# A change to a kernel

A Trainium2 kernel in raw Bass. Each change is traced through the code before it is run; then its result is given, and at the end why.

## The inputs

From the reference program:

~~~python
kernel_name = 'mk_sandwich_d1_jaxref_r8_a56e11'
_drawn_inputs = setup_inputs
def setup_inputs(seed: int=0):
    np.random.seed(seed)
    _w = jnp.asarray
    def _L0_attn_setup():
        import jax, jax.numpy as jnp
        import numpy as np
        DIM = 128
        BATCH = 4
        SEQ = 512
        key = jax.random.key(seed)
        ks = jax.random.split(key, 5)
        s = 1.0 / np.sqrt(DIM)
        x = jax.random.normal(ks[0], (BATCH, SEQ, DIM), dtype=jnp.float32)
        W_in = jax.random.uniform(ks[1], (DIM, DIM), jnp.float32, -s, s)
        b_in = jax.random.uniform(ks[2], (DIM,), jnp.float32, -s, s)
        W_out = jax.random.uniform(ks[3], (DIM, DIM), jnp.float32, -s, s)
        b_out = jax.random.uniform(ks[4], (DIM,), jnp.float32, -s, s)
        decay = jnp.float32(0.25)
        mix = jnp.float32(0.5)
        return {'x': x, 'W_in': W_in, 'b_in': b_in, 'W_out': W_out, 'b_out': b_out, 'decay': decay, 'mix': mix}
    _L0_attn_in = _L0_attn_setup()
    def _L0_ffn_setup():
        import jax, jax.numpy as jnp
        import numpy as np
        E = 8
        TOPK = 2
        D = 128
        F = 512
        B, S = (2, 64)
        def _gmm(x, W, expert_onehot):
            return jnp.einsum('te,td,edf->tf', expert_onehot, x, W)
        key = jax.random.key(seed)
        k1, k2, k3, k4, k5 = jax.random.split(key, 5)
        scale_d = 1.0 / np.sqrt(D)
        scale_f = 1.0 / np.sqrt(F)
        return {'inputs': jax.random.normal(k1, (B, S, D), jnp.float32), 'gate_kernel': jax.random.normal(k2, (D, E), jnp.float32) * scale_d, 'w0': jax.random.normal(k3, (E, D, F), jnp.float32) * scale_d, 'w1': jax.random.normal(k4, (E, D, F), jnp.float32) * scale_d, 'wo': jax.random.normal(k5, (E, F, D), jnp.float32) * scale_f}
    _L0_ffn_in = _L0_ffn_setup()
    _d = {'L0_attn_x': _L0_attn_in['x'], 'L0_attn_W_in': _L0_attn_in['W_in'], 'L0_attn_b_in': _L0_attn_in['b_in'], 'L0_attn_W_out': _L0_attn_in['W_out'], 'L0_attn_b_out': _L0_attn_in['b_out'], 'L0_attn_decay': _L0_attn_in['decay'], 'L0_attn_mix': _L0_attn_in['mix'], 'L0_ffn_gate_kernel': _L0_ffn_in['gate_kernel'], 'L0_ffn_w0': _L0_ffn_in['w0'], 'L0_ffn_w1': _L0_ffn_in['w1'], 'L0_ffn_wo': _L0_ffn_in['wo']}
    _x0 = _d['L0_attn_x']
    _d['L0_attn_x'] = jax.random.normal(jax.random.fold_in(jax.random.key(seed), 1), (8, 512, 128), dtype=_x0.dtype)
    del _x0
    return _d
def setup_inputs(seed=0):
    import zlib
    import numpy as np
    out = dict(_drawn_inputs(seed))
    spreads = {}
    factors = {}
    for name, (base, spread) in spreads.items():
        noise = np.random.default_rng([zlib.crc32(name.encode()), seed]).standard_normal(out[name].shape)
        drawn = base * np.exp(spread * noise) if base else spread * noise
        out[name] = jnp.asarray(drawn.astype(out[name].dtype))
    for name, factor in factors.items():
        out[name] = (out[name] * factor).astype(out[name].dtype)
    return out
~~~

## The kernel

This version passes the check below. Parts that the changes do not touch are left out, as marked.

~~~python
from contextlib import ExitStack
import concourse.bass as bass
from concourse import mybir
F32 = mybir.dt.float32
F32R = mybir.dt.float32r
BF16 = mybir.dt.bfloat16
I32 = mybir.dt.int32
U32 = mybir.dt.uint32
ALU = mybir.AluOpType
ACT = mybir.ActivationFunctionType
AX = mybir.AxisListType
P = 128
B, S, D = 8, 512, 128
E, F, K = 8, 512, 2
T = B * S
G = S // P
FC = F // P
EPS = 1e-5
REGION = T + P
ROW = D + 3
TILES = T * K // P + E - 1
SPARE = TILES - T * K // P
NO_PAIR = 2 * K * T
WCOLS = E * F
W_CHUNKS = WCOLS // D
BIAS_ROWS = 96
STEP = 8
# ... lines 28 to 34 stand in the diff
ROWS = 3
REST = 4
# ... lines 37 to 44 stand in the diff
    with ctx:
        def sb(name, shape, dt=F32):
            return ctx.enter_context(nc.sbuf_tensor("sb_" + name, shape, dt))
        def sem(name):
            return ctx.enter_context(nc.semaphore(name))
        def pair(name, shape, dt=F32):
# ... lines 51 to 54 left out
        w_raw = sb("w_raw", [P, 3 * WCOLS])
# ... lines 56 to 69 left out
        ones_f = sb("ones_f", [P, P])
# ... lines 71 to 81 left out
        tile_f = sb("tile_f", [P, LAST_TILES])
# ... lines 83 to 93 left out
        early = sb("early", [P, 12 * S])
# ... lines 95 to 103 left out
        onehot = pair("onehot", [P, K, G, E], BF16)
        taken = pair("taken", [P, G + 1, E], BF16)
        rank_f = pair("rank_f", [P, G, E])
        place4 = pair("place4_", [P, K, G, E])
        place = [sb(f"place{n}", [P, K, G], I32) for n in range(ROWS)]
# ... lines 109 to 126 stand in the diff
        tile_row_i = sb("tile_row_i", [P, TILES], I32)
        pad_start_i = sb("pad_start_i", [P, E], I32)
        taken_rows = sb("taken_rows", [P, RING, ROW])
        y_rows = [sb(f"y_rows{n}", [P, D]) for n in range(Y_SLOTS)]
# ... lines 131 to 133 left out
        y_pair = pair("y_pair", [P, PAIRS], I32)
        x_hi, x_lo = pair("x_hi", [P, P], F32R), pair("x_lo", [P, P], F32R)
        gatedT = pair("gatedT", [P, F])
# ... lines 137 to 152 stand in the diff
        bank = [ctx.enter_context(nc.psum_tensor(f"bank{n}", [P, 512], F32)) for n in range(8)]
        p_xeT, p_l1, p_l2, p_gatedT = bank[:4]
# ... lines 155 to 158 left out
        def p_second(b):
            return bank[5] if b == 1 else bank[7]
        def before_in(bank_of, b):
            return max([n for n in range(b) if bank_of(n) is bank_of(b)], default=-1)
        s_x = [sem(f"x_in{n}") for n in range(5)]
        s_small, s_bias_in = sem("small_in"), sem("bias_in")
        s_w_in = [sem("w0_in"), sem("w1_in"), sem("wo_in")]
        s_w_hi, s_w0_lo, s_w1_lo = sem("w_hi"), sem("w0_lo"), sem("w1_lo")
        s_pool_const, s_pool_step, s_const = sem("pool_const"), sem("pool_step"), sem("const")
        s_wT_ps, s_wT = sem("wT_ps"), sem("wT")
        s_apart = sem("waited_apart")
# ... lines 170 to 173 left out
        a = {n: sem("a_" + n) for n in names_a.split()}
        s_sent = [sem(f"rows_sent{n}") for n in range(ROWS)]
        rest = {n: sem("rest_" + n) for n in "stats mv sd rs nm".split()}
        s_spare, s_pads = sem("spare_rows"), sem("pads")
        s_b, s_table = sem("table_step"), sem("table")
        names_c = ("xeT_ps x_hi x_lo l1_ps l2_ps silu gated gatedT_ps gatedT y_ps y not_first y_pair "
                   "tanh signed y_weight")
# ... lines 181 to 189 stand in the diff
                eng.wait_ge(s, value)
        def wait_apart(eng, s, value):
            eng.wait_ge(s, value).then_inc(s_apart, 1)
        def sent_by(b):
            return 16 * K * G * (b // ROWS + 1)
        def tiles_of_phase(p):
            first = STEP * (p - 1)
            return range(first, first + STEP if p < PHASES else TILES)
# ... lines 198 to 206 left out
        def sums(n):
            return half_of_pairs(n // G, 0)[:, n % G, :]
# ... lines 209 to 213 left out
        def is_batch(b):
            return 0 <= b < B
        block = ctx.enter_context(nc.Block())
        @block.sync
        def _(sp):
            tokens = x_in.rearrange("b (j p) d -> p (b j) d", p=P)
            def load_x(n, first, end):
                sp.dma_start(x[:, first * G:end * G],
                             tokens[:, first * G:end * G]).then_inc(s_x[n], 16)
# ... lines 223 to 228 left out
            sp.dma_start(b_rows[:], b_out_in.rearrange("(o n) -> o n", o=1).broadcast_to(
                [BIAS_ROWS, D])).then_inc(s_bias_in, 16)
            load_x(1, 1, 2)
            load_x(2, 2, 3)
            sp.wait_ge(s_small, 16 * 6)
# ... lines 234 to 244 left out
            for p in range(1, PHASES + 1):
                if p == PHASES:
                    sp.wait_ge(a["count"], B)
# ... lines 248 to 252 left out
                sp.wait_ge(s_table, p)
                for b in range(max(0, p - ROWS + 1), p + 1):
                    sp.wait_ge(s_sent[b % ROWS], sent_by(b))
                if p == PHASES:
                    sp.wait_ge(s_pads, 16 * E)
                    sp.wait_ge(s_spare, 16 * SPARE)
                for t in tiles_of_phase(p):
                    wait(sp, c["y_pair"], (t - RING) // PAIRS + 1)
                    load_tile(t)
# ... lines 262 to 284 stand in the diff
            pool.memset(before_b[:], 1.0)
            pool.memset(ones_f[:], 1.0)
# ... lines 287 to 303 left out
            def late_power(k, late, b, mv, sd, rs):
                pool.wait_ge(a[f"mv{k}"], b + 1)
                pool.tensor_tensor(sd[:], mv[:, :, 1], eps[:].broadcast_to([P, G]),
                                   ALU.add).then_inc(a[f"late{k}"], 1)
# ... lines 308 to 343 left out
            def one_over_sd(g, first, end):
                pool.wait_ge(d["mv"], end)
                pool.tensor_tensor(
                    sd4[:, first * G:end * G], mv4[:, first * G:end * G, 1],
                    eps[:].broadcast_to([P, (end - first) * G]), ALU.add).then_inc(d["sd"], 1)
                pool.wait_ge(d["sd"], g + 1)
                pool.tensor_tensor(
                    rs4[:, first * G:end * G], sd4[:, first * G:end * G],
                    minus_half[:].broadcast_to([P, (end - first) * G]),
                    ALU.pow).then_inc(d["rs"], 1)
# ... lines 354 to 360 stand in the diff
                subtract_hi(pool, first, size // 2)
                subtract_hi(pool, first + size // 2, size // 2).then_inc(s_w0_lo, 1)
            for b in (0, 1):
                for n in range(K * G):
                    send_row(b, n)
# ... lines 366 to 382 stand in the diff
                act.dma_start(to[:], of.rearrange("(o n) -> o n", o=1).broadcast_to(
                    [P, 1])).then_inc(s_small, 16)
# ... lines 385 to 389 left out
            def root(k, b, mv, sd):
                act.wait_ge(a[f"mv{k}"], b + 1)
                act.activation(sd[b % 2][:], mv[b % 2][:, :, 1], ACT.Sqrt,
                               bias=eps[:]).then_inc(a[f"sd{k}"], 1)
            def rest_root():
                act.wait_ge(rest["mv"], 1)
                act.activation(rest_sd[:], rest_mv[:, :, 1], ACT.Sqrt,
                               bias=eps[:]).then_inc(rest["sd"], 1)
            def normalise1(b, first, end):
                rs, nm, at = rs1[b % 2], nm1[b % 2], 0
                if b >= REST:
                    rs, nm, at = rest_rs, rest_nm, (b - REST) * G
                if first == 0 and b < REST:
                    act.wait_ge(a["nm1"], b + 1)
                elif first == 0:
                    act.wait_ge(rest["nm"], 1)
                for j in range(first, end):
                    last = act.activation(xn1[b % 2][:, j, :], x_tile(b, j), ACT.Identity,
                                          scale=rs[:, at + j:at + j + 1],
                                          bias=nm[:, at + j:at + j + 1])
                if end == G:
                    last.then_inc(a["xn1"], 1)
            def shift(b):
# ... lines 413 to 415 left out
                act.activation(shifted[b % 2][:, 1:S], p_first(b)[:, 0:S - 1], ACT.Copy,
                               scale=one_minus_mix[:]).then_inc(a["shifted"], 1)
            def relu(b):
                act.wait_ge(a["hidden_ps"], b + 1)
                act.activation(hidden[b % 2], p_first(b)[:], ACT.Relu,
                               bias=b_in[:]).then_inc(a["hidden"], 1)
            def normalise3(b, first, end):
                n, to = b % 2, row[b % ROWS]
# ... lines 424 to 428 left out
                for j in range(first, end):
                    last = act.activation(to[:, j, 0:D], x_tile(b, j), ACT.Identity,
                                          scale=rs3[n][:, j:j + 1], bias=nm3[n][:, j:j + 1])
# ... lines 432 to 481 left out
            def take_y(t):
                if is_tile(t):
# ... lines 484 to 488 left out
                    act.activation(y_rows[t % Y_SLOTS][:], p_y[t % 2][:, 0:D], ACT.Copy,
                                   scale=y_weight[group % 2][:, t % PAIRS:t % PAIRS + 1]
                                   ).then_inc(c["y"], 1)
            def tanh_of_gaps(t):
                if not is_tile(t) or (t % PAIRS != PAIRS - 1 and t != TILES - 1):
                    return
                first, group = t - t % PAIRS, t // PAIRS
# ... lines 496 to 509 stand in the diff
            shift(0)
            root(1, 1, mv1, sd1)
# ... lines 512 to 546 left out
            for k, s, t in slots():
# ... lines 548 to 550 left out
                a_slot(k, s, 0)
                gate_curve(t - 1)
# ... lines 553 to 562 stand in the diff
            dve.memset(minus_half[:], -0.5)
            for n in range(2):
# ... lines 565 to 571 stand in the diff
                dve.wait_ge(s_pool_const, 1)
                dve.tensor_copy(expert_f[:], expert_i[:])
                dve.tensor_scalar(region_f[:], expert_i[:], float(REGION), None, ALU.mult)
# ... lines 575 to 577 left out
                dve.tensor_scalar(one_minus_mix[:], mix[:], -1.0, 1.0, ALU.mult,
                                  ALU.add).then_inc(s_const, 1)
# ... lines 580 to 584 left out
                dve.tensor_copy(w_outT[:], p_wT[:, D:2 * D]).then_inc(s_wT, 1)
            def split_bias():
# ... lines 587 to 589 left out
                dve.tensor_tensor(b_rest, b_rows[:], b_part[0][:],
                                  ALU.subtract).then_inc(s_const, 1)
# ... lines 592 to 594 left out
                dve.tensor_tensor(b_rest2, b_rest, b_part[1][:],
                                  ALU.subtract).then_inc(s_const, 1)
# ... lines 597 to 671 left out
            def add_nm2(b):
                if b == 0:
                    dve.wait_ge(a["nm2"], B)
                    dve.wait_ge(a["xn2"], B)
                dve.tensor_tensor(x[:, b * G:(b + 1) * G], x[:, b * G:(b + 1) * G],
                                  nm2[:, b * G:(b + 1) * G, None].broadcast_to([P, G, D]),
                                  ALU.add).then_inc(d["x1"], 1)
# ... lines 679 to 701 left out
            def choose(b):
# ... lines 703 to 707 left out
                dve.tensor_tensor(
                    onehot[n][:].rearrange("p k j e -> p (k j) e"),
                    expert_f[:, None, :].broadcast_to([P, K * G, E]),
                    choice_f[n][:].rearrange("p k j -> p (k j)")[:, :, None].broadcast_to(
                        [P, K * G, E]), ALU.is_equal).then_inc(a["onehot"], 1)
                dve.tensor_copy(row[b % ROWS][:, :, D + 1], choice_f[n][:, 0, :])
                dve.wait_ge(a["onehot"], b + 1)
                dve.tensor_tensor(taken[n][:, 0:G, :], onehot[n][:, 0], onehot[n][:, 1],
                                  ALU.add).then_inc(a["taken"], 1)
                dve.wait_ge(a["taken"], b + 1)
                with nc.allow_low_precision("whole numbers up to 32"):
                    dve.tensor_reduce(taken[1 - n][:, G, :],
                                      taken[n][:].rearrange("p j e -> p e j"), axis=AX.X,
                                      op=ALU.add).then_inc(a["total"], 1)
            def put(b):
                n = b % 2
                dve.wait_ge(a["rank_ps"], b + 1)
                dve.tensor_tensor(rank_f[n][:],
# ... lines 726 to 732 stand in the diff
                    dve.tensor_tensor(pad_start_i[:], p_second(b)[:, G * E:(G + 1) * E],
                                      region_f[:], ALU.add)
                dve.tensor_scalar(count_i[n][:], p_second(b)[:, G * E:(G + 1) * E],
                                  float(P - 1 if b == B - 1 else 0), None,
                                  ALU.add).then_inc(a["count"], 1)
# ... lines 738 to 743 left out
                with nc.allow_low_precision("whole numbers below 2 ** 24"):
                    dve.tensor_reduce(place[b % ROWS][:], place4[n][:], axis=AX.X,
                                      op=ALU.add).then_inc(a["place"], 1)
            steps = [0]
            def signal(ins):
                steps[0] += 1
                ins.then_inc(s_b, 1)
                return steps[0]
            done = {}
            def full_tiles(p):
                dve.wait_ge(a["count"], p + 1)
                done["tiles"] = signal(dve.tensor_scalar(
                    tiles_i[:], count_i[p % 2][:], P.bit_length() - 1, None,
                    ALU.arith_shift_right))
                dve.wait_ge(s_b, done["tiles"])
# ... lines 759 to 779 stand in the diff
                done["expert"] = signal(dve.tensor_reduce(
# ... lines 781 to 787 stand in the diff
                done["skipped"] = signal(dve.tensor_reduce(skipped[:, 0:n], past_skip[:, 0:n, 0:E],
                                                           axis=AX.X, op=ALU.add))
                dve.tensor_scalar(tile_chunk_i[:, tiles.start:tiles.stop],
                                  tile_expert[:, tiles.start:tiles.stop], float(E - 1),
                                  float(FC), ALU.min, ALU.mult)
            def rows_of_tiles(p):
                n, tiles = len(tiles_of_phase(p)), tiles_of_phase(p)
                dve.wait_ge(s_b, done["skipped"])
                dve.scalar_tensor_tensor(
                    out=tile_row_i[:, tiles.start:tiles.stop], in0=tile_f[:, 0:n],
# ... lines 798 to 870 stand in the diff
                    if n % 2 == 0:
                        dve.wait_ge(s_w_hi, W_SPLITS // 2 + n // 2 + 1)
                    last = subtract_hi(dve, start + n % 2 * size // 2, size // 2)
                if end == W_SPLITS:
                    last.then_inc(s_w1_lo, 1)
# ... lines 876 to 895 stand in the diff
                        put(2)
                    if table:
                        full_tiles(p)
                elif s == 0 and k == 0:
# ... lines 900 to 963 left out
            def pairs_of_tiles(t):
# ... lines 965 to 968 left out
                for old in range(first - 2 * PAIRS, first - PAIRS):
                    wait(dve, s_y_sent[old % Y_SLOTS], 16 * (old // Y_SLOTS + 1))
# ... lines 971 to 974 left out
                dve.tensor_tensor(y_pair[group % 2][:, 0:n], not_first[:, 0:n],
                                  taken_rows[:, ring:ring + n, D],
                                  ALU.add).then_inc(c["y_pair"], 1)
                dve.wait_ge(c["tanh"], group + 1)
                dve.scalar_tensor_tensor(
                    out=signed[:, 0:n], in0=not_first[:, 0:n], scalar=-0.5,
                    in1=tanh_gap[group % 2][:, 0:n], op0=ALU.add,
                    op1=ALU.mult).then_inc(c["signed"], 1)
                dve.wait_ge(c["signed"], group + 1)
                dve.tensor_scalar(y_weight[group % 2][:, 0:n], signed[:, 0:n], 0.5, None,
                                  ALU.add).then_inc(c["y_weight"], 1)
            def sum_pairs(g, b):
                dve.wait_ge(s_pairs_in[g], 16)
                dve.tensor_tensor(half_of_pairs(b, 0), half_of_pairs(b, 0), half_of_pairs(b, 1),
                                  ALU.add).then_inc(d["m"], 1)
            def stats_of(b):
                dve.wait_ge(d["m"], b + 1)
                for n in range(b * G, (b + 1) * G):
                    last = dve.bn_stats(stats4[:, n, :], sums(n))
                last.then_inc(d["stats"], 1)
            def aggregate(b):
                dve.wait_ge(d["stats"], b + 1)
# ... lines 997 to 1030 stand in the diff
            def start2(b):
                sums2(b)
# ... lines 1033 to 1089 left out
            for k, s, t in slots():
                rest_part(t)
                if k in ROUNDS:
                    a_slot(k, s, 0)
                times_gate_curve(t - 1)
# ... lines 1095 to 1139 stand in the diff
            pe.wait_ge(s_small, 16 * 6)
            pe.transpose(p_wT[:, 0:D], w_in, ident[:])
            pe.transpose(p_wT[:, D:2 * D], w_out, ident[:]).then_inc(s_wT_ps, 1)
            def turn1(b):
                pe.wait_ge(a["xn1"], b + 1)
                wait(pe, a["x1"], before_in(p_first, b) + 1)
# ... lines 1146 to 1167 left out
            def turn2(b):
                pe.wait_ge(a["xn2"], b + 1)
                wait(pe, a["count"], before_in(p_second, b) + 1)
# ... lines 1171 to 1319 left out
~~~

## The check

Each version is built for the chip and then run in the instruction-level simulator with its race detector on. The run must end, and the outputs must be finite and agree with the reference within bounds. A version can fail by a data race, a semaphore race, a deadlock, NaN or inf, wrong values, a read of memory that it has not written, or a refusal by the build. The simulator fills memory that was never written with NaN and refuses most reads of bytes that still belong to an earlier tile. The race detector takes semaphore waits and drains, with what follows from them, as order. Queue order serves between TensorE's matmuls and transposes, except in the row-tile case below; on another engine it does not order a compute instruction's write after an earlier compute instruction's read, whatever the distance. It also counts as data races, when nothing orders them, two engines on one PSUM bank and 32-partition quadrant, reads included; two matmuls from different row tiles of one tiling mode into one bank and quadrant; and two Pool instructions in which different Q7 cores both read or both write the same 16 partitions, the cores being counted from each operand's start partition. A wait on an engine's compute instruction covers its earlier compute instructions. Most reads of SBUF or PSUM bytes last written under another tensor's name are refused, padding included.

## Change 1, to the kernel above

~~~diff
--- before.py
+++ after.py
@@ -28,7 +28,9 @@
 PHASES = B - 1
 FULL_TILES = STEP * (PHASES - 1)
 LAST_TILES = TILES - FULL_TILES
-OLD_TILES = FULL_TILES + STEP + E - 1
+OLD5_TILES = FULL_TILES + STEP
+OLD6_TILES = FULL_TILES + STEP + E - 1
+CLASSES = 3
 ROUNDS = range(PHASES - 1)
 RING = 16
 Y_SLOTS = 4
@@ -37,8 +39,9 @@
 PAIRS = 4
 ROOT2, ROOT3 = 3, 3
 W_SPLITS = 8
-HERE, NORMED_HERE = 5, 6
-GROUPS = ((0, 1), (1, 3), (3, 5), (5, 7), (7, 8))
+LOADS = ((0, 2), (2, 4), (4, 6), (6, 7), (7, 8))
+ROOTS = ((0, 2), (2, 4), (4, 7), (7, 8))
+ADDED, NORMED = 2, 5
 def sandwich_kernel(nc, x_in, w_in_in, b_in_in, w_out_in, b_out_in, decay_in, mix_in,
                     gate_in, w0_in, w1_in, wo_in, out):
     ctx = ExitStack()
@@ -109,18 +112,18 @@
         count_i = pair("count_i", [P, E], I32)
         tiles_i = sb("tiles_i", [P, E], I32)
         full = sb("full", [P, E])
-        count6_i = sb("count6_i", [P, E], I32)
-        first17, last16, skip16 = (sb(n, [P, w]) for n, w in (
-            ("first17", 2 * E + 1), ("last16", 2 * E), ("skip16", 2 * E)))
-        avail16, ends16 = (sb(n, [P, 2 * E]) for n in ("avail16", "ends16"))
-        second_class = sb("second_class", [P, LAST_TILES])
+        count5_i, count6_i = (sb(n, [P, E], I32) for n in ("count5_i", "count6_i"))
+        firsts = sb("firsts", [P, CLASSES * E + 1])
+        lasts, skip, avail = (sb(n, [P, CLASSES * E]) for n in ("lasts", "skip", "avail"))
+        class_of = sb("class_of", [P, CLASSES - 1, LAST_TILES])
         used = sb("used", [P, E + 1])
-        avail = sb("avail", [P, E])
-        ends = sb("ends", [P, E + 1])
-        clipped = sb("clipped", [P, E + 1])
-        take = sb("take", [P, E])
-        skip = sb("skip", [P, E])
-        past, past_skip = (sb(n, [P, LAST_TILES, 2 * E]) for n in ("past", "past_skip"))
+        ends = sb("ends", [P, CLASSES * E + 1])
+        clipped = sb("clipped", [P, 2 * E + 1])
+        take = sb("take", [P, 2 * E])
+        past, past_skip = (sb(n, [P, STEP, 2 * E]) for n in ("past", "past_skip"))
+        last_past, last_past_skip = (
+            early[:, n * S:n * S + LAST_TILES * CLASSES * E].rearrange(
+                "p (t e) -> p t e", t=LAST_TILES) for n in (4, 6))
         skipped = sb("skipped", [P, LAST_TILES])
         tile_expert = sb("tile_expert", [P, TILES])
         tile_chunk_i = sb("tile_chunk_i", [P, TILES], I32)
@@ -137,16 +140,12 @@
         silu = [w_raw[:, n * F:(n + 1) * F] for n in (0, 1)]
         gated = [w_raw[:, n * F:(n + 1) * F] for n in (2, 3)]
         pair_cols = G * K * D
-        pairs_in = [w_raw[:, 4 * F + n * pair_cols:4 * F + (n + 1) * pair_cols] for n in range(5)]
-        pairs_in += [early[:, n * pair_cols:(n + 1) * pair_cols] for n in range(2)]
-        pairs_in += [w_raw[:, 4 * F + 5 * pair_cols:4 * F + 6 * pair_cols]]
         def pairs_of(first, end):
-            if first in (5, 6):
-                return early[:, (first - 5) * pair_cols:(end - 5) * pair_cols]
-            at = 4 * F + min(first, 5) * pair_cols
-            return w_raw[:, at:at + (end - first) * pair_cols]
+            if first >= 6:
+                return early[:, (first - 6) * pair_cols:(end - 6) * pair_cols]
+            return w_raw[:, 4 * F + first * pair_cols:4 * F + end * pair_cols]
         def half_of_pairs(b, k):
-            return pairs_in[b].rearrange("p (j k d) -> p j k d", k=K, d=D)[:, :, k, :]
+            return pairs_of(b, b + 1).rearrange("p (j k d) -> p j k d", k=K, d=D)[:, :, k, :]
         stats4 = sb("stats4", [P, B * G, 6])
         mv4 = sb("mv4", [P, B * G, 2])
         sd4, rs4, nm4 = (sb(n, [P, B * G]) for n in ("sd4", "rs4", "nm4"))
@@ -181,9 +180,9 @@
         c = {n: sem("c_" + n) for n in names_c.split()}
         s_rows_in = [sem(f"tile_in{n}") for n in range(RING)]
         s_y_sent = [sem(f"y_sent{n}") for n in range(Y_SLOTS)]
-        names_d = "out_end m stats mv sd rs nm normed normed_here normed_end out x1"
+        names_d = "m stats mv sd rs nm centred normed added here x1"
         d = {n: sem("d_" + n) for n in names_d.split()}
-        s_pairs_in = [sem(f"pairs_in{n}") for n in range(len(GROUPS))]
+        s_pairs_in = [sem(f"pairs_in{n}") for n in range(len(LOADS))]
         s_out = sem("out_written")
         def wait(eng, s, value):
             if value > 0:
@@ -262,23 +261,30 @@
             def wait_sent(tiles):
                 for n in range(Y_SLOTS):
                     sp.wait_ge(s_y_sent[n], 16 * len(range(n, tiles, Y_SLOTS)))
-            wait_sent(OLD_TILES)
             pairs = pair_rows[:].rearrange("(b p n) d -> p b (n d)", b=B, p=P)
-            for g, (first, end) in enumerate(GROUPS):
-                if end == B:
+            for g, (first, end) in enumerate(LOADS):
+                if g == 0:
+                    wait_sent(OLD5_TILES)
+                elif end == B - 1:
+                    wait_sent(OLD6_TILES)
+                elif end == B:
                     wait_sent(TILES)
                 sp.dma_start(pairs_of(first, end).rearrange("p (b n) -> p b n", b=end - first),
                              pairs[:, first:end]).then_inc(s_pairs_in[g], 16)
-            results = out.rearrange("b (j p) d -> p b j d", p=P)
-            for g, (first, end) in enumerate(GROUPS):
-                if end <= HERE:
-                    sp.wait_ge(d["out"], end)
-                else:
-                    sp.wait_ge(d["out_end"], end - HERE)
-                sp.dma_start(results[:, first:end],
-                             x[:, first * G:end * G].rearrange("p (b j) d -> p b j d", j=G)
-                             ).then_inc(s_out, 16)
-            sp.wait_ge(s_out, 16 * len(GROUPS))
+            results = out.rearrange("b (j p) d -> p (b j) d", p=P)
+            def store(first, end):
+                sp.dma_start(results[:, first:end], x[:, first:end]).then_inc(s_out, 16)
+            sp.wait_ge(d["here"], 2)
+            store(ADDED * G, 4 * G)
+            sp.wait_ge(d["added"], ADDED)
+            store(0, ADDED * G)
+            sp.wait_ge(d["here"], 5)
+            store(4 * G, 7 * G)
+            sp.wait_ge(d["here"], 6)
+            store(7 * G, 7 * G + 2)
+            sp.wait_ge(d["here"], 7)
+            store(7 * G + 2, 8 * G)
+            sp.wait_ge(s_out, 16 * 5)
         @block.gpsimd
         def _(pool):
             pool.memset(ident[:], 0.0)
@@ -354,7 +360,7 @@
             def add_normed(b):
                 pool.wait_ge(d["normed"], b + 1)
                 pool.tensor_tensor(x[:, b * G:(b + 1) * G], x[:, b * G:(b + 1) * G],
-                                   half_of_pairs(b, 0), ALU.add).then_inc(d["out"], 1)
+                                   half_of_pairs(b, 0), ALU.add).then_inc(d["added"], 1)
             for n in range(W_SPLITS // 2):
                 pool.wait_ge(s_w_hi, n + 1)
                 first, size = w_split(n)
@@ -366,17 +372,15 @@
             for k, s, t in slots():
                 a_slot(k, s)
                 send_y(t - 4)
-                if t == OLD_TILES + 7:
-                    one_over_sd(0, *GROUPS[0])
-            one_over_sd(1, *GROUPS[1])
-            add_normed(0)
-            one_over_sd(2, *GROUPS[2])
+                if t == OLD5_TILES + 9:
+                    one_over_sd(0, *ROOTS[0])
+                elif t == OLD5_TILES + 13:
+                    one_over_sd(1, *ROOTS[1])
+                elif t == OLD5_TILES + 14:
+                    add_normed(0)
+            one_over_sd(2, *ROOTS[2])
             add_normed(1)
-            add_normed(2)
-            one_over_sd(3, *GROUPS[3])
-            add_normed(3)
-            one_over_sd(4, *GROUPS[4])
-            add_normed(4)
+            one_over_sd(3, *ROOTS[3])
         @block.scalar
         def _(act):
             for to, of in ((decay, decay_in), (mix, mix_in)):
@@ -496,14 +500,12 @@
                 n, ring = t + 1 - first, first % RING
                 act.activation(tanh_gap[group % 2][:, 0:n], taken_rows[:, ring:ring + n, D + 2],
                                ACT.Tanh, scale=0.5).then_inc(c["tanh"], 1)
-            def normalise4(g, b):
-                act.wait_ge(d["nm"], g + 1)
-                for n in range(b * G, (b + 1) * G):
-                    last = act.activation(sums(n), sums(n), ACT.Identity,
-                                          scale=rs4[:, n:n + 1], bias=nm4[:, n:n + 1])
-                    if b == B - 1:
-                        last.then_inc(d["normed_end"], 1)
-                if b < B - 1:
+            def normalise4(g, n):
+                if n % G == 0:
+                    act.wait_ge(d["nm"], g + 1)
+                last = act.activation(sums(n), sums(n), ACT.Identity, scale=rs4[:, n:n + 1],
+                                      bias=nm4[:, n:n + 1])
+                if n % G == G - 1:
                     last.then_inc(d["normed"], 1)
             root(1, 0, mv1, sd1)
             normalise1(0, 0, G)
@@ -553,10 +555,11 @@
                 a_slot(k, s, 1)
                 gated_turned(t - 2)
                 a_slot(k, s, 2)
-            for g, (first, end) in enumerate(GROUPS):
-                for b in range(first, end):
-                    if b != NORMED_HERE:
-                        normalise4(g, b)
+                if OLD5_TILES + 11 <= t < OLD5_TILES + 17:
+                    normalise4(0, t - OLD5_TILES - 11)
+            for g, (first, end) in enumerate(ROOTS):
+                for n in range(max(first * G, 6), min(end, NORMED) * G):
+                    normalise4(g, n)
         @block.vector
         def _(dve):
             dve.memset(eps[:], EPS)
@@ -565,7 +568,7 @@
                 dve.memset(shifted[n][:, 0:1], 0.0)
             dve.memset(b_parts[:], 0.0)
             dve.memset(used[:], 0.0)
-            dve.memset(first17[:], 0.0)
+            dve.memset(firsts[:], 0.0)
             dve.memset(ends[:], 0.0)
             dve.memset(taken[0][:, G, :], 0.0).then_inc(s_const, 1)
             def constants():
@@ -726,7 +729,10 @@
                                   p_second(b)[:, 0:G * E].rearrange("p (j e) -> p j e", j=G),
                                   region_f[:, None, :].broadcast_to([P, G, E]),
                                   ALU.add).then_inc(a["rank"], 1)
-                if b == B - 2:
+                if b == B - 3:
+                    dve.tensor_scalar(count5_i[:], p_second(b)[:, G * E:(G + 1) * E],
+                                      float(P - 1), None, ALU.add)
+                elif b == B - 2:
                     dve.tensor_scalar(count6_i[:], p_second(b)[:, G * E:(G + 1) * E],
                                       float(P - 1), None, ALU.add)
                 elif b == B - 1:
@@ -759,21 +765,21 @@
                 done["full"] = signal(dve.tensor_scalar(full[:], tiles_i[:], float(P), None,
                                                         ALU.mult))
                 dve.wait_ge(s_b, done["full"])
-                done["avail"] = signal(dve.tensor_tensor(avail[:], full[:], used[:, 0:E],
+                done["avail"] = signal(dve.tensor_tensor(avail[:, 0:E], full[:], used[:, 0:E],
                                                          ALU.subtract))
             def expert_ends(p):
                 dve.wait_ge(s_b, done["avail"])
                 done["ends"] = signal(dve.tensor_tensor_scan(
-                    ends[:, 1:], ones_f[:, 0:E], avail[:], 0.0, ALU.mult, ALU.add))
+                    ends[:, 1:E + 1], ones_f[:, 0:E], avail[:, 0:E], 0.0, ALU.mult, ALU.add))
             def experts_past(p):
                 n = len(tiles_of_phase(p))
                 done["skip"] = signal(dve.scalar_tensor_tensor(
-                    out=skip[:], in0=used[:, 1:], scalar=float(REGION), in1=full[:], op0=ALU.add,
+                    out=skip[:, 0:E], in0=used[:, 1:], scalar=float(REGION), in1=full[:], op0=ALU.add,
                     op1=ALU.subtract))
                 dve.wait_ge(s_b, done["ends"])
                 done["past"] = signal(dve.tensor_tensor(
                     past[:, 0:n, 0:E], tile_f[:, 0:n, None].broadcast_to([P, n, E]),
-                    ends[:, None, 1:].broadcast_to([P, n, E]), ALU.is_ge))
+                    ends[:, None, 1:E + 1].broadcast_to([P, n, E]), ALU.is_ge))
             def experts_of_tiles(p):
                 n, tiles = len(tiles_of_phase(p)), tiles_of_phase(p)
                 dve.wait_ge(s_b, done["past"])
@@ -781,7 +787,7 @@
                     tile_expert[:, tiles.start:tiles.stop], past[:, 0:n, 0:E], axis=AX.X, op=ALU.add))
                 done["past_skip"] = signal(dve.tensor_tensor(
                     past_skip[:, 0:n, 0:E], past[:, 0:n, 0:E],
-                    skip[:, None, :].broadcast_to([P, n, E]), ALU.mult))
+                    skip[:, None, 0:E].broadcast_to([P, n, E]), ALU.mult))
             def rows_skipped(p):
                 n, tiles = len(tiles_of_phase(p)), tiles_of_phase(p)
                 dve.wait_ge(s_b, done["past_skip"])
@@ -798,73 +804,104 @@
                     scalar=used[:, 0:1], in1=skipped[:, 0:n], op0=ALU.add,
                     op1=ALU.add).then_inc(s_table, 1)
             def use_tiles(p):
-                done["clipped"] = signal(dve.tensor_scalar(clipped[:], ends[:], float(STEP * P),
-                                                           None, ALU.min))
+                n = 2 * E if p == PHASES - 1 else E
+                done["clipped"] = signal(dve.tensor_scalar(
+                    clipped[:, 0:n + 1], ends[:, 0:n + 1], float(STEP * P), None, ALU.min))
                 dve.wait_ge(s_b, done["clipped"])
-                done["take"] = signal(dve.tensor_tensor(take[:], clipped[:, 1:], clipped[:, 0:E],
-                                                        ALU.subtract))
-                dve.wait_ge(s_b, done["take"])
-                done["used"] = signal(dve.tensor_tensor(used[:, 0:E], used[:, 0:E], take[:],
-                                                        ALU.add))
-            def last_old():
-                dve.wait_ge(a["count"], B - 1)
+                done["take"] = signal(dve.tensor_tensor(take[:, 0:n], clipped[:, 1:n + 1],
+                                                        clipped[:, 0:n], ALU.subtract))
+                for first in range(0, n, E):
+                    dve.wait_ge(s_b, done["used" if first else "take"])
+                    done["used"] = signal(dve.tensor_tensor(
+                        used[:, 0:E], used[:, 0:E], take[:, first:first + E], ALU.add))
+            def class_ends6():
+                dve.wait_ge(a["count"], PHASES)
+                dve.tensor_scalar(tiles_i[:], count_i[(PHASES - 1) % 2][:], P.bit_length() - 1,
+                                  None, ALU.arith_shift_right)
                 done["tiles"] = signal(dve.tensor_scalar(
-                    tiles_i[:], count6_i[:], P.bit_length() - 1, None, ALU.arith_shift_right))
+                    count5_i[:], count5_i[:], P.bit_length() - 1, None, ALU.arith_shift_right))
                 dve.wait_ge(s_b, done["tiles"])
-                dve.tensor_scalar(first17[:, E:2 * E], tiles_i[:], float(P), None, ALU.mult)
-                dve.tensor_scalar(last16[:, 0:E], tiles_i[:], float(P), None, ALU.mult)
+                dve.tensor_scalar(lasts[:, E:2 * E], tiles_i[:], float(P), None, ALU.mult)
+                done["full"] = signal(dve.tensor_scalar(full[:], count5_i[:], float(P), None,
+                                                        ALU.mult))
+                dve.wait_ge(s_b, done["full"])
+                dve.tensor_tensor(lasts[:, 0:E], full[:], lasts[:, E:2 * E], ALU.min)
+                dve.tensor_tensor(firsts[:, E:2 * E], full[:], lasts[:, E:2 * E], ALU.min)
                 dve.wait_ge(s_b, done["used"])
-                done["old"] = signal(dve.tensor_copy(first17[:, 0:E], used[:, 0:E]))
-            def last_new():
+                done["firsts"] = signal(dve.tensor_copy(firsts[:, 0:E], used[:, 0:E]))
+            def class_ends7():
+                dve.wait_ge(s_b, done["used"])
+                done["tiles"] = signal(dve.tensor_scalar(
+                    count6_i[:], count6_i[:], P.bit_length() - 1, None, ALU.arith_shift_right))
+                dve.tensor_tensor(lasts[:, 0:E], full[:], used[:, 0:E], ALU.max)
+                dve.tensor_tensor(firsts[:, E:2 * E], full[:], used[:, 0:E], ALU.max)
+                dve.tensor_copy(firsts[:, 0:E], used[:, 0:E])
+                dve.wait_ge(s_b, done["tiles"])
+                dve.tensor_scalar(firsts[:, 2 * E:3 * E], count6_i[:], float(P), None, ALU.mult)
+                done["firsts"] = signal(dve.tensor_scalar(lasts[:, E:2 * E], count6_i[:], float(P),
+                                                          None, ALU.mult))
+            def last_ends7():
                 dve.wait_ge(a["count"], B)
-                dve.wait_ge(s_b, done["old"])
                 done["tiles"] = signal(dve.tensor_scalar(
                     tiles_i[:], count_i[(B - 1) % 2][:], P.bit_length() - 1, None,
                     ALU.arith_shift_right))
                 dve.wait_ge(s_b, done["tiles"])
-                done["last"] = signal(dve.tensor_scalar(last16[:, E:], tiles_i[:], float(P), None,
-                                                        ALU.mult))
-                dve.wait_ge(s_b, done["last"])
-                done["avail"] = signal(dve.tensor_tensor(avail16[:], last16[:],
-                                                         first17[:, 0:2 * E], ALU.subtract))
+                done["firsts"] = signal(dve.tensor_scalar(lasts[:, 2 * E:], tiles_i[:], float(P),
+                                                          None, ALU.mult))
+            def class_stretches(classes):
+                n = classes * E
+                dve.wait_ge(s_b, done["firsts"])
+                done["avail"] = signal(dve.tensor_tensor(avail[:, 0:n], lasts[:, 0:n],
+                                                         firsts[:, 0:n], ALU.subtract))
                 done["skip"] = signal(dve.scalar_tensor_tensor(
-                    out=skip16[:], in0=first17[:, 1:], scalar=float(REGION), in1=last16[:],
-                    op0=ALU.add, op1=ALU.subtract))
-            def last_ends():
+                    out=skip[:, 0:n], in0=firsts[:, 1:n + 1], scalar=float(REGION),
+                    in1=lasts[:, 0:n], op0=ALU.add, op1=ALU.subtract))
+                dve.wait_ge(s_b, done["avail"])
+                done["ends"] = signal(dve.tensor_tensor_scan(
+                    ends[:, 1:n + 1], ones_f[:, 0:n], avail[:, 0:n], 0.0, ALU.mult, ALU.add))
                 dve.wait_ge(s_b, done["skip"])
                 done["skip"] = signal(dve.tensor_scalar(
-                    skip16[:, E - 1:E], skip16[:, E - 1:E], float(-E * REGION), None, ALU.add))
-                done["ends"] = signal(dve.tensor_tensor_scan(
-                    ends16[:], ones_f[:, 0:2 * E], avail16[:], 0.0, ALU.mult, ALU.add))
-            def last_past():
-                dve.wait_ge(s_b, done["ends"])
+                    skip[:, E - 1:n - 1:E], skip[:, E - 1:n - 1:E], float(-E * REGION), None,
+                    ALU.add))
+            def class_past(classes, over):
+                n, tiles = classes * E, over.shape[1]
+                dve.wait_ge(s_b, done["skip"])
                 done["past"] = signal(dve.tensor_tensor(
-                    past[:], tile_f[:, :, None].broadcast_to([P, LAST_TILES, 2 * E]),
-                    ends16[:, None, :].broadcast_to([P, LAST_TILES, 2 * E]), ALU.is_ge))
+                    over, tile_f[:, 0:tiles, None].broadcast_to([P, tiles, n]),
+                    ends[:, None, 1:n + 1].broadcast_to([P, tiles, n]), ALU.is_ge))
+            def class_skipped(p, classes, over, over_skip):
+                n, tiles = classes * E, over.shape[1]
+                to = tile_expert[:, tiles_of_phase(p).start:tiles_of_phase(p).stop]
                 dve.wait_ge(s_b, done["past"])
-                done["class"] = signal(dve.tensor_reduce(
-                    tile_expert[:, FULL_TILES:], past[:], axis=AX.X, op=ALU.add))
-            def last_skipped():
                 done["past_skip"] = signal(dve.tensor_tensor(
-                    past_skip[:], past[:],
-                    skip16[:, None, :].broadcast_to([P, LAST_TILES, 2 * E]), ALU.mult))
+                    over_skip, over, skip[:, None, 0:n].broadcast_to([P, tiles, n]), ALU.mult))
+                done["class"] = signal(dve.tensor_reduce(to, over, axis=AX.X, op=ALU.add))
+            def class_rows(p, classes, over_skip):
+                tiles = over_skip.shape[1]
+                to = tile_expert[:, tiles_of_phase(p).start:tiles_of_phase(p).stop]
                 dve.wait_ge(s_b, done["past_skip"])
-                done["skipped"] = signal(dve.tensor_reduce(skipped[:], past_skip[:], axis=AX.X,
-                                                           op=ALU.add))
-            def last_experts():
-                done["second"] = signal(dve.tensor_scalar(
-                    second_class[:], tile_expert[:, FULL_TILES:], float(E), float(-E), ALU.is_ge,
-                    ALU.mult))
-                dve.wait_ge(s_b, done["second"])
-                done["expert"] = signal(dve.tensor_tensor(
-                    tile_expert[:, FULL_TILES:], tile_expert[:, FULL_TILES:], second_class[:],
-                    ALU.add))
+                done["skipped"] = signal(dve.tensor_reduce(skipped[:, 0:tiles], over_skip,
+                                                           axis=AX.X, op=ALU.add))
+                dve.wait_ge(s_b, done["class"])
+                for n in range(classes - 1):
+                    done["class"] = signal(dve.tensor_scalar(
+                        class_of[:, n, 0:tiles], to, float((n + 1) * E), float(-E), ALU.is_ge,
+                        ALU.mult))
+            def class_experts(p, classes, tiles):
+                start, stop = tiles_of_phase(p).start, tiles_of_phase(p).stop
+                to = tile_expert[:, start:stop]
+                dve.wait_ge(s_b, done["class"])
+                for n in range(classes - 1):
+                    if n:
+                        dve.wait_ge(s_b, done["expert"])
+                    done["expert"] = signal(dve.tensor_tensor(to, to, class_of[:, n, 0:tiles],
+                                                              ALU.add))
                 dve.wait_ge(s_b, done["expert"])
-                dve.tensor_scalar(tile_chunk_i[:, FULL_TILES:], tile_expert[:, FULL_TILES:],
-                                  float(E - 1), float(FC), ALU.min, ALU.mult)
+                dve.tensor_scalar(tile_chunk_i[:, start:stop], to, float(E - 1), float(FC),
+                                  ALU.min, ALU.mult)
                 dve.scalar_tensor_tensor(
-                    out=tile_row_i[:, FULL_TILES:], in0=tile_f[:], scalar=first17[:, 0:1],
-                    in1=skipped[:], op0=ALU.add, op1=ALU.add).then_inc(s_table, 1)
+                    out=tile_row_i[:, start:stop], in0=tile_f[:, 0:tiles], scalar=firsts[:, 0:1],
+                    in1=skipped[:, 0:tiles], op0=ALU.add, op1=ALU.add).then_inc(s_table, 1)
             def split_rest(first, end):
                 for n in range(first, end):
                     start, size = w_split(W_SPLITS // 2 + n // 2)
@@ -876,20 +913,37 @@
             def a_slot(k, s, part):
                 b1, b2, p = k + 4, k + 3, k + 2
                 has1, has2 = is_batch(b1), is_batch(b2)
-                table = 1 <= p < PHASES
-                if p == PHASES:
+                table = 1 <= p < PHASES - 1
+                if p == PHASES - 1:
                     if s == 0 and part == 0:
-                        last_old()
+                        class_ends6()
+                    elif s == 1 and part == 1:
+                        class_stretches(2)
+                    elif s == 2 and part == 0:
+                        class_past(2, past[:])
+                    elif s == 2:
+                        class_skipped(p, 2, past[:], past_skip[:])
+                    elif s == 3 and part == 1:
+                        class_rows(p, 2, past_skip[:])
+                    elif s == 4 and part == 0:
+                        class_experts(p, 2, STEP)
+                    elif s == 5 and part == 0:
+                        use_tiles(p)
+                    elif s == 5:
+                        class_ends7()
+                elif p == PHASES:
+                    if s == 0 and part == 0:
+                        last_ends7()
                     elif s == 0:
-                        last_new()
+                        class_stretches(3)
                     elif s == 1 and part == 0:
-                        last_ends()
+                        class_past(3, last_past)
                     elif s == 1:
-                        last_past()
+                        class_skipped(p, 3, last_past, last_past_skip)
                     elif s == 2 and part == 0:
-                        last_skipped()
+                        class_rows(p, 3, last_past_skip)
                     elif s == 2:
-                        last_experts()
+                        class_experts(p, 3, LAST_TILES)
                     return
                 if s == 0 and part == 0:
                     if k == 0:
@@ -997,34 +1051,30 @@
                 for n in range(b * G, (b + 1) * G):
                     last = dve.bn_aggr(mv4[:, n, :], stats4[:, n, :])
                 last.then_inc(d["mv"], 1)
-            def offset(g):
-                first, end = GROUPS[g]
+            def offset(g, end):
+                first = ROOTS[g][0]
                 dve.wait_ge(d["rs"], g + 1)
                 dve.scalar_tensor_tensor(out=nm4[:, first * G:end * G],
                                          in0=mv4[:, first * G:end * G, 0], scalar=-1.0,
                                          in1=rs4[:, first * G:end * G], op0=ALU.mult,
                                          op1=ALU.mult).then_inc(d["nm"], 1)
-            def normalise4(g, b):
-                dve.wait_ge(d["nm"], g + 1)
-                for n in range(b * G, (b + 1) * G):
-                    last = dve.tensor_scalar(sums(n), sums(n), rs4[:, n:n + 1], nm4[:, n:n + 1],
-                                             ALU.mult, ALU.add)
-                last.then_inc(d["normed_here"], 1)
             def add_normed(b):
-                if b == NORMED_HERE:
-                    dve.wait_ge(d["normed_here"], 1)
-                else:
-                    dve.wait_ge(d["normed"], b + 1)
+                dve.wait_ge(d["normed"], b + 1)
                 dve.tensor_tensor(x[:, b * G:(b + 1) * G], x[:, b * G:(b + 1) * G],
-                                  half_of_pairs(b, 0), ALU.add).then_inc(d["out_end"], 1)
-            def add_last():
-                for j in range(0, G, 2):
-                    dve.wait_ge(d["normed_end"], j + 2)
-                    last = dve.tensor_tensor(
-                        x[:, (B - 1) * G + j:(B - 1) * G + j + 2],
-                        x[:, (B - 1) * G + j:(B - 1) * G + j + 2],
-                        half_of_pairs(B - 1, 0)[:, j:j + 2], ALU.add)
-                last.then_inc(d["out_end"], 1)
+                                  half_of_pairs(b, 0), ALU.add).then_inc(d["here"], 1)
+            def centre(b):
+                dve.wait_ge(d["mv"], b + 1)
+                dve.tensor_tensor(half_of_pairs(b, 0), half_of_pairs(b, 0),
+                                  mv4[:, b * G:(b + 1) * G, 0:1].broadcast_to([P, G, D]),
+                                  ALU.subtract).then_inc(d["centred"], 1)
+            def add_scaled(g, b, first, end):
+                dve.wait_ge(d["centred"], b - NORMED + 1)
+                dve.wait_ge(d["rs"], g + 1)
+                for n in range(b * G + first, b * G + end):
+                    last = dve.scalar_tensor_tensor(
+                        out=x[:, n, :], in0=sums(n), scalar=rs4[:, n:n + 1], in1=x[:, n, :],
+                        op0=ALU.mult, op1=ALU.add)
+                last.then_inc(d["here"], 1)
             def start1(b):
                 sums1(b)
                 mean_var(1, b, mv1, stats1)
@@ -1095,45 +1145,55 @@
                 pairs_of_tiles(t)
                 if k in ROUNDS:
                     a_slot(k, s, 1)
-                if t == OLD_TILES + 5:
+                after = t - OLD5_TILES
+                if after == 6:
                     sum_pairs(0, 0)
-                elif t == OLD_TILES + 6:
+                    sum_pairs(0, 1)
+                elif after == 7:
                     stats_of(0)
+                elif after == 8:
+                    stats_of(1)
                     aggregate(0)
-                elif t == OLD_TILES + 7:
-                    sum_pairs(1, 1)
+                    aggregate(1)
+                elif after == 9:
                     sum_pairs(1, 2)
-                elif t == OLD_TILES + 8:
-                    stats_of(1)
-                    offset(0)
-                if t >= FULL_TILES + 4 and t % 2 == 0 and is_batch((t - FULL_TILES) // 2 - 2):
-                    add_nm2((t - FULL_TILES) // 2 - 2)
-            stats_of(2)
-            aggregate(1)
-            aggregate(2)
-            sum_pairs(2, 3)
-            sum_pairs(2, 4)
-            stats_of(3)
-            stats_of(4)
-            offset(1)
-            aggregate(3)
+                    sum_pairs(1, 3)
+                elif after == 10:
+                    stats_of(2)
+                    offset(0, 2)
+                elif after == 11:
+                    stats_of(3)
+                elif after == 12:
+                    aggregate(2)
+                    aggregate(3)
+                    sum_pairs(2, 4)
+                elif after == 13:
+                    sum_pairs(2, 5)
+                    stats_of(4)
+                elif after == 14:
+                    offset(1, 4)
+                if t >= FULL_TILES - 4 and is_batch(t - FULL_TILES + 4):
+                    add_nm2(t - FULL_TILES + 4)
+            stats_of(5)
             aggregate(4)
-            sum_pairs(3, 5)
+            aggregate(5)
             sum_pairs(3, 6)
-            stats_of(5)
             stats_of(6)
-            offset(2)
-            aggregate(5)
             aggregate(6)
+            centre(5)
+            centre(6)
+            add_normed(2)
+            add_normed(3)
+            offset(2, NORMED)
+            add_scaled(2, 5, 0, G)
+            add_scaled(2, 6, 0, G)
             sum_pairs(4, 7)
             stats_of(7)
-            offset(3)
             aggregate(7)
-            normalise4(3, 6)
-            offset(4)
-            add_normed(5)
-            add_normed(6)
-            add_last()
+            add_normed(4)
+            centre(7)
+            add_scaled(3, 7, 0, 2)
+            add_scaled(3, 7, 2, G)
         @block.tensor
         def _(pe):
             pe.wait_ge(s_pool_const, 1)
~~~

### Trace

1. Hunks in order, without judgement.
- Constants: `OLD5_TILES` = 48+8 = 56, `OLD6_TILES` = 63, `CLASSES` = 3; `LOADS`, `ROOTS`, `ADDED`, `NORMED` replace `GROUPS`.
- Buffers: `firsts` [P,25], `lasts/skip/avail` [P,24], `ends` [P,25], `past` cut to [P,8,16]; `last_past`, `last_past_skip` become views of `early`.
- Pair buffers: 0 to 5 in `w_raw`, 6 and 7 in `early`.
- Semaphores: `centred`, `added`, `here` replace `out`, `out_end` and the `normed_*` pair.
- SP: new load waits and five stores. Pool: new `one_over_sd` and `add_normed` slots. ACT: `normalise4` per token tile.
- DVE: `put` saves `count5_i`; phase 6 uses two classes, phase 7 three; new tail with `centre` and `add_scaled`; `add_nm2` starts at t=44.

2. Does the `early` view collide? With S=512, `last_past` is columns 2048 to 2600 (23·24=552) and `last_past_skip` 3072 to 3624. Pairs 6 and 7 take `early[:, 0:2048]`. None overlap, and `early` ends at 6144. DVE first writes `last_past` at k=5, after `dve.wait_ge(a["count"], B)`, when batch 7 has passed its first layer. The list of other tenants of `early` is left out. Each value is written by DVE under that name before it is read.

3. Are 56 tiles enough for batches 0 to 5? Their 6144 pairs give at most 48+7=55 ceiling tiles. Phases 1 to 5 take floor tiles of counts no later than batch 5. Phase 6 takes class 0 up to `min(full, lasts[:, E:2 * E])`, then class 1. If class 0 fills all 8 places, at most 7 old tiles remain. If it runs out, what remains is one partial tile per expert, at most 8, and phase 7 puts it first. Both cases end by tile 56. For batches 0 to 6, 56+7=63. Phase 6 has at least 49 floor tiles against the 48 required. The scatters still in flight touch other rows.

4. Class arithmetic. `skip[e] = firsts[e+1] + REGION - lasts[e]`, with -8·REGION at `E - 1:n - 1:E`: n=16 gives index 7, n=24 gives 7 and 15. Going from region 7 back to 0 should change the base by -7·REGION, which is REGION-8·REGION. `firsts[:, 16]` in phase 6 and `firsts[:, 24]` in phase 7 come from the memset, so they are initialised. `class_of` subtracts 8 at counts of at least 8 and again at 16, and `min` with 7 caps the spare tiles. `use_tiles(6)` adds `take[0:8]`, waits on `done["used"]`, then adds `take[8:16]`; the amounts are contiguous because class 0 is used up before class 1.

5. DVE hazards, since queue order does not cover a write after a read. `class_ends6`: `count5_i` is shifted after count ≥ 7, which covers `put(5)`; the wait on `tiles` precedes both products, and the wait on `full` precedes both mins. Could `class_ends7` overwrite `firsts[:, 0:E]` while the phase 6 `tile_row_i` instruction reads it? That instruction increments only `s_table`. `use_tiles(6)` issues `clipped` after it and waits on `done["clipped"]`, and a wait covers earlier instructions; closed. In `class_ends7`, `max` reads `full` and `used`, both settled. `class_stretches` issues the scan before waiting on `skip`, and the later in-place `skip` has a higher step number, so `class_past` waiting on it covers `ends`. `class_rows` signals `skipped` before `class_of`; `class_experts` waits on later steps.

6. Does dropping phase 6 from `table` skip batch 7's work? At k=4, `b2`=7. The `return` stands inside `elif p == PHASES`, so p=6 falls through to it. `put(7)` writes `count_i[1]`, while `class_ends6` reads `count_i[0]`.

7. `add_nm2` moves from t=52 to t=44..51. Could ACT still be reading `x` in `normalise3(7)`? The first call waits for `nm2` and `xn2` at 8. `slots` is left out; phase 7's table is published at k=5, s=2 and must precede tile 48, which fits t=42, so t=44 follows k=4. DVE has also passed count ≥ 8, and `times_gate_curve(t - 1)` for a tile near 43 consumes ACT output from after round 4, by its name. The body is left out, so this is the least visible order; no printed line breaks it.

8. Slot schedule. Pool sends tile 55 at t=59 by `send_y(t - 4)`, and DVE first waits on pairs at t=62. mv=2 at 64, Pool root 0 at 65, `offset(0, 2)` at 66, ACT n=0 at 67 and n=3 at 70, where Pool adds batch 0. mv=4 at 68, root 1 at 69, `offset(1, 4)` at 70. Each wait points to an earlier or the same slot. ACT runs n=0..5 over t=67..72; Pool needs slots to t=74 for `send_y(70)`, so those slots exist. The tail runs 6..7, 8..15, 16..19, and nothing for ROOTS[3], giving `normed`=5 in batch order.

9. Tail deadlock? DVE reaches mv=7 before `offset(2, NORMED)` waits for rs=3; Pool's `one_over_sd(2)` needs only mv=7. `add_normed(2)` and `(3)` need nm=2, already given. Pool's `add_normed(1)` needs `normed`=2, and root 3 needs mv=8, which DVE gives before `add_scaled(3, ...)`. `add_normed(4)` needs nm=3, which is earlier. Loads 3 and 4 need 63 and 71 sends, all in Pool's slots.

10. Values and stores. `centre` waits mv ≥ b+1, which also covers the `bn_stats` read; `centred` targets are 1, 2, 3. `add_scaled` computes x + (sum-mean)·rs, the same normalisation. `here` counts batch 2, 3, 5, 6, 4, then the two halves of 7. SP waits 2 for tiles 8..15, 5 for 16..27, 6 for 28..29, 7 for 30..31; `added` 2 covers 0..7. Five stores match `16 * 5`. The merged `(b j)` stride is uniform, as in `tokens`.

11. Operands: all new DVE inputs are SBUF and start at partition 0, so the two-input quadrant hazard of the Trainium skill's VectorE page does not arise. The new buffers take less than the shrunken `past` pair frees.

12. No fault was reached. The riskiest accesses are the `early` views and early `add_nm2`; the first is closed by `dve.wait_ge(a["count"], B)`, the second rests partly on unprinted slots. The forecast is that the check passes.

Verdict before the run: it passes the check (chance of passing: 80 in 100).

### Result

The version passed the check.

## Why change 1 passed

A near version failed with a data race:

~~~text
RaceCondition: Single-core race (core 0)
READ(sb_early) without proper synchronization with prior op WRITE(sb_early) which is DVE instruction #690, but this READ is only synchronized with DVE instructions through #688.
Prior Instruction I-3939 : DVE TensorTensor wait:S[table_step]>=86 out=[dt.float32@sb_early_set+3072:[[6144, 128], [1, 552]]] in=[dt.float32@sb_early_set+2048:[[6144, 128], [1, 552]], dt.float32@sb_skip_set:[[24, 128], [0, 23], [1, 24]]] op=AluOpType.mult  update:S[table_step]++1
[cut]
~~~

From that version to this one:

~~~diff
--- before.py
+++ after.py
@@ -864,5 +864,5 @@
                     skip[:, E - 1:n - 1:E], skip[:, E - 1:n - 1:E], float(-E * REGION), None,
                     ALU.add))
-            def class_past(classes, over, over_skip):
+            def class_past(classes, over):
                 n, tiles = classes * E, over.shape[1]
                 dve.wait_ge(s_b, done["skip"])
@@ -880,4 +880,5 @@
                 tiles = over_skip.shape[1]
                 to = tile_expert[:, tiles_of_phase(p).start:tiles_of_phase(p).stop]
+                dve.wait_ge(s_b, done["past_skip"])
                 done["skipped"] = signal(dve.tensor_reduce(skipped[:, 0:tiles], over_skip,
                                                            axis=AX.X, op=ALU.add))
@@ -920,5 +921,5 @@
                         class_stretches(2)
                     elif s == 2 and part == 0:
-                        class_past(2, past[:], past_skip[:])
+                        class_past(2, past[:])
                     elif s == 2:
                         class_skipped(p, 2, past[:], past_skip[:])
@@ -937,5 +938,5 @@
                         class_stretches(3)
                     elif s == 1 and part == 0:
-                        class_past(3, last_past, last_past_skip)
+                        class_past(3, last_past)
                     elif s == 1:
                         class_skipped(p, 3, last_past, last_past_skip)
~~~

The place that the near version broke is the hand-over of `over_skip` from `class_skipped` to `class_rows`. In phase 7 `class_skipped` writes `last_past_skip` with a multiply signalled as `done["past_skip"]`, then issues the `done["class"]` reduce. One slot part later `class_rows` reduces the same bytes into `skipped`. Both are DVE instructions. The rule, from the stated check and the message, is that DVE queue order does not order a read after a write; a semaphore wait or a drain must cover the writer. The line that does so is `dve.wait_ge(s_b, done["past_skip"])` at the head of `class_rows`.

The near version lacks that line; its only other difference is an `over_skip` parameter that `class_past` does not use. Its message names the writer: DVE #690, a multiply to `sb_early` +3072 over 552 columns (23 tiles by 24 entries), from +2048 and `sb_skip`. That is the phase 7 multiply. The read was synchronised only through #688. The reader's entry is cut, but the only printed read of those bytes after the multiply is the `skipped` reduce, and the repair adds its wait just before it. Phase 6 calls the same function and gets the same wait; the near version lacked it there too, and the part of the message shown names only the phase 7 buffer.

The Trainium skill's VectorE page says the DRAIN does not make a same-engine read-after-write safe, but measured one intervening DVE op as removing the staleness. The `done["class"]` reduce intervenes here, so the checker is stricter than that measurement.

On a chip. No chip run of this version is shown, and a pass in the simulator leaves that open.

The trace in hindsight. The forecast was right. One traced statement is false, without effect on the forecast: step 11 says that all new DVE inputs are SBUF, but the new `count5_i` instruction in `put` reads `p_second(b)`, which is PSUM; it has only that one tensor input, so the two-input hazard still does not arise. Steps 3, 8, 9 and 10 recount correctly: 55 and 63 tiles, roots at t=65 and 69, and store waits 2, 5, 6 and 7. The deciding hand-over was missed, though. Step 5 listed the DVE hazards but said of `class_rows` only that it "signals `skipped` before `class_of`", never testing its read of `over_skip` against the multiply, and step 12 named other accesses as riskiest. Step 2 (tenants of `early`) and step 7 (`slots` and `times_gate_curve`) rested on left-out lines; the pass settles both doubts for the simulator.

To carry over. When a chain of DVE instructions is split into functions called from separate slots, check for each function that a wait or an explicit drain, in it or passed earlier on the engine, covers the step that wrote every buffer it reads, even when the writer is an earlier instruction on the same engine.
